# A change to a kernel

A Trainium2 kernel in raw Bass. Each change is traced through the code before it is run; then its result is given, and at the end why.

## The inputs

From the reference program:

~~~python
kernel_name = 'mk_recurrent_d1_jaxref_r8_56b3d5'
~~~

The reference program's inputs, by name, type and shape:

~~~text
L0_attn_inputs: float32 [16, 512, 128]
L0_attn_W_rkv: float32 [128, 384]
L0_attn_b_rkv: float32 [384]
L0_attn_W_o: float32 [128, 128]
L0_attn_b_o: float32 [128]
L0_attn_nu_log: float32 [128]
L0_attn_gamma_log: float32 [128]
L0_ffn_weight: float32 [128, 128]
L0_ffn_bias: float32 [128]
~~~

## The kernel

This version passes the check below.

~~~python
import concourse.bass as bass
from concourse import mybir
from contextlib import ExitStack
def build(nc, x_in, w_rkv, b_rkv, w_o, b_o, nu_log, gamma_log, w_ffn, b_ffn, out):
    f32, fp8 = mybir.dt.float32, mybir.dt.float8e4
    ALU, ACT, AX = mybir.AluOpType, mybir.ActivationFunctionType, mybir.AxisListType
    SEQS, L, D = x_in.shape
    P = 128
    TPP = L // P
    W = TPP * D
    GS = 4
    NG = SEQS // GS
    TILES = GS * TPP
    QB = 32
    BPS = W // QB
    BPW = D // QB
    FP6_MAX = 7.5
    EPS_LN, EPS_SCALE, EPS_DEN = 1e-5, 1e-30, 1e-6
    FP8_SHIFT = 64.0
    DEN_SCALE = 2.0 ** -32
    LN_EXP_SET, SILU_TANH_SET = 6, 18
    x_v = x_in.rearrange("s (p j) f -> p s (j f)", j=TPP)
    out_v = out.rearrange("s (p j) f -> p s (j f)", j=TPP)
    ctx = ExitStack()
    with ctx:
        def sb(name, shape, dt=f32):
            return ctx.enter_context(nc.sbuf_tensor(name, shape, dt))
        def ps(name):
            return ctx.enter_context(nc.psum_tensor(name, [P, W], f32))
        def sem(name):
            return ctx.enter_context(nc.semaphore(name))
        x_all = sb("x_all", [P, SEQS * W])
        xnT_all = sb("xnT_all", [P, SEQS * W])
        xdT_all = sb("xdT_all", [P, SEQS * W])
        stats = sb("stats", [P, TILES, 6])
        mean2 = sb("mean2", [P, TILES])
        negmean = sb("negmean", [P, TILES])
        mdiff = sb("mdiff", [P, TILES])
        m2 = sb("m2", [P, TILES])
        var = sb("var", [P, TILES])
        rstd = sb("rstd", [P, TILES])
        xn = sb("xn", [P, GS, W])
        absmax = sb("absmax", [P, GS * BPS])
        scale = sb("scale", [P, GS * BPS])
        iscale = sb("iscale", [P, GS * BPS])
        q = sb("q", [P, GS, W], fp8)
        xd = sb("xd", [P, GS, W])
        k = sb("k", [P, GS, W])
        kv = sb("kv", [P, GS, W])
        num = sb("num", [P, GS, W])
        den = sb("den", [P, GS, W])
        recept = sb("recept", [P, GS, W])
        gate = sb("gate", [P, GS, W])
        gated = sb("gated", [P, GS, W])
        wrkv_sb = sb("wrkv_sb", [P, 3 * D])
        wo_sb = sb("wo_sb", [P, D])
        wos_sb = sb("wos_sb", [P, D])
        wf_sb = sb("wf_sb", [P, D])
        wq = sb("wq", [P, D], fp8)
        wd = sb("wd", [P, D])
        wdT = sb("wdT", [P, D])
        wmax = sb("wmax", [P, BPW])
        wscale = sb("wscale", [P, BPW])
        wiscale = sb("wiscale", [P, BPW])
        ident = sb("ident", [P, P])
        cols = sb("cols", [P, 7])
        b_r, b_k, b_v, b_oc, b_f, nu, gl = (cols[:, c:c + 1] for c in range(7))
        half_br = sb("half_br", [P, 1])
        nu_gl = sb("nu_gl", [P, 1])
        exp_nu = sb("exp_nu", [P, 1])
        lam = sb("lam", [P, 1])
        gam1 = sb("gam1", [P, 1])
        gam = sb("gam", [P, 1])
        eps_ln_den = sb("eps_ln_den", [P, 1])
        minus_half = sb("minus_half", [P, TILES])
        xnT_ps, xdT_ps, k_ps, v_ps = ps("xnT_ps"), ps("xdT_ps"), ps("k_ps"), ps("v_ps")
        r_ps, z_ps, s_ps, o_ps = ps("r_ps"), ps("z_ps"), ps("s_ps"), ps("o_ps")
        w_loaded = sem("w_loaded")
        cols_loaded = sem("cols_loaded")
        ident_zero = sem("ident_zero")
        ident_ready = sem("ident_ready")
        consts_ready = sem("consts_ready")
        nu_gl_ready = sem("nu_gl_ready")
        exps_ready = sem("exps_ready")
        wd_ready = sem("wd_ready")
        wdT_done = sem("wdT_done")
        wdT_ready = sem("wdT_ready")
        wos_ready = sem("wos_ready")
        wchain = sem("wchain")
        act_chain = sem("act_chain")
        x_first = [sem(f"x_first{s}") for s in range(GS)]
        x_loaded = sem("x_loaded")
        stored = sem("stored")
        stats_done = sem("stats_done")
        moments = sem("moments")
        var_ready = sem("var_ready")
        rstd_ready = sem("rstd_ready")
        xn_ready = sem("xn_ready")
        absmax_ready = sem("absmax_ready")
        scale_ready = sem("scale_ready")
        iscale_ready = sem("iscale_ready")
        q_ready = sem("q_ready")
        xd_ready = sem("xd_ready")
        xnT_done = sem("xnT_done")
        xdT_done = sem("xdT_done")
        xnT_ready = sem("xnT_ready")
        xdT_ready = sem("xdT_ready")
        k_done = sem("k_done")
        v_done = sem("v_done")
        r_done = sem("r_done")
        z_done = sem("z_done")
        s_done = sem("s_done")
        o_done = sem("o_done")
        k_ready = sem("k_ready")
        kv_ready = sem("kv_ready")
        y2_ready = sem("y2_ready")
        y1_ready = sem("y1_ready")
        den_ready = sem("den_ready")
        num_ready = sem("num_ready")
        ln_ready = sem("ln_ready")
        inv_ready = sem("inv_ready")
        ratio_ready = sem("ratio_ready")
        recept_ready = sem("recept_ready")
        gate_ready = sem("gate_ready")
        mixed_ready = sem("mixed_ready")
        gated_ready = sem("gated_ready")
        result_ready = sem("result_ready")
        block = ctx.enter_context(nc.Block())
        def seq(g, s):
            return bass.ds(g * (GS * W) + s * W, W)
        def blocks(ap):
            return ap.rearrange("p (b i) -> p b i", i=QB)
        def spread(ap):
            n = ap.shape[1]
            return ap.rearrange("p (b i) -> p b i", i=1).to_broadcast([P, n, QB])
        @block.sync
        def _(sp):
            for s in range(GS):
                sp.dma_start(x_all[:, s * W:(s + 1) * W], x_v[:, s, :]).then_inc(x_first[s], 16)
            for g in range(1, NG):
                sp.dma_start(x_all[:, g * GS * W:(g + 1) * GS * W].rearrange("p (s n) -> p s n", s=GS),
                             x_v[:, g * GS:(g + 1) * GS, :]).then_inc(x_loaded, 16)
                sp.wait_ge(x_loaded, g * 16)
            with sp.Fori(0, NG) as g:
                for s in range(GS):
                    sp.wait_ge(result_ready, g * GS + (s + 1))
                    sp.dma_start(out_v[:, bass.ds(g * GS + s, 1), :].rearrange("p s n -> p (s n)"),
                                 x_all[:, seq(g, s)]).then_inc(stored, 16)
            sp.wait_ge(stored, SEQS * 16)
        @block.gpsimd
        def _(pool):
            nc.gpsimd.memset(ident[:, :], 0.0).then_inc(ident_zero, 1)
            nc.gpsimd.memset(minus_half[:, :], -0.5).then_inc(ident_zero, 1)
            pool.wait_ge(ident_zero, 2)
            nc.gpsimd.affine_select(out=ident[:, :], in_=ident[:, :], compare_op=ALU.not_equal, fill=1.0, base=0,
                                    pattern=[[-1, P]], channel_multiplier=1).then_inc(ident_ready, 1)
            def inv_std(g):
                pool.wait_ge(var_ready, g + 1)
                nc.gpsimd.tensor_tensor(rstd[:, :], var[:, :], minus_half[:, :], ALU.pow).then_inc(rstd_ready, 1)
            def dequantise(g):
                pool.wait_ge(ident_ready, 1)
                pool.wait_ge(q_ready, g + 1)
                nc.gpsimd.tensor_tensor(blocks(xd[:, :, :].rearrange("p s n -> p (s n)")),
                                        blocks(q[:, :, :].rearrange("p s n -> p (s n)")),
                                        spread(scale[:, :]), ALU.mult).then_inc(xd_ready, 1)
            def ratios(g):
                for s in range(GS):
                    pool.wait_ge(num_ready, g * GS + (s + 1))
                    pool.wait_ge(inv_ready, g * GS + (s + 1))
                    nc.gpsimd.tensor_tensor(num[:, s, :], num[:, s, :], den[:, s, :], ALU.mult)\
                        .then_inc(ratio_ready, 1)
            inv_std(0)
            dequantise(0)
            with pool.Fori(0, NG - 1) as g:
                inv_std(g + 1)
                ratios(g)
                dequantise(g + 1)
            ratios(NG - 1)
        @block.vector
        def _(dve):
            def statistics(g):
                for j in range(TILES):
                    if type(g) is int:
                        if j % TPP == 0:
                            dve.wait_ge(x_first[j // TPP], 16)
                    elif j == 0:
                        dve.wait_ge(x_loaded, g * 16)
                    ins = nc.vector.bn_stats(stats[:, j, :], x_all[:, bass.ds(g * (GS * W) + j * D, D)])
                ins.then_inc(stats_done, 1)
                dve.wait_ge(stats_done, g + 1)
                nc.vector.tensor_tensor(mdiff[:, :], stats[:, :, 1], stats[:, :, 4], ALU.subtract)\
                    .then_inc(moments, 1)
                nc.vector.tensor_tensor(m2[:, :], stats[:, :, 2], stats[:, :, 5], ALU.add).then_inc(moments, 1)
                nc.vector.tensor_tensor(mean2[:, :], stats[:, :, 1], stats[:, :, 4], ALU.add).then_inc(moments, 1)
                dve.wait_ge(moments, g * 5 + 1)
                nc.vector.scalar_tensor_tensor(mdiff[:, :], mdiff[:, :], D / 4.0, mdiff[:, :], ALU.mult, ALU.mult)\
                    .then_inc(moments, 1)
                dve.wait_ge(moments, g * 5 + 3)
                nc.vector.tensor_scalar(negmean[:, :], mean2[:, :], -0.5, None, ALU.mult)
                dve.wait_ge(moments, g * 5 + 4)
                nc.vector.tensor_tensor(m2[:, :], m2[:, :], mdiff[:, :], ALU.add).then_inc(moments, 1)
                dve.wait_ge(moments, g * 5 + 5)
                nc.vector.tensor_scalar(var[:, :], m2[:, :], 1.0 / D, EPS_LN, ALU.mult, ALU.add)\
                    .then_inc(var_ready, 1)
            def normalise(g):
                dve.wait_ge(rstd_ready, g + 1)
                for j in range(TILES):
                    c = j % TPP
                    nc.vector.tensor_scalar(xn[:, j // TPP, c * D:(c + 1) * D],
                                            x_all[:, bass.ds(g * (GS * W) + j * D, D)],
                                            negmean[:, j:j + 1], rstd[:, j:j + 1], ALU.add, ALU.mult)\
                        .then_inc(xn_ready, 1)
            def quantise(g):
                dve.wait_ge(xn_ready, (g + 1) * TILES)
                nc.vector.tensor_reduce(absmax[:, :], xn[:, :, :].rearrange("p s (b i) -> p (s b) i", i=QB), AX.X,
                                        ALU.max, apply_absolute_value=True).then_inc(absmax_ready, 1)
                dve.wait_ge(absmax_ready, g + 1)
                nc.vector.tensor_scalar(scale[:, :], absmax[:, :], FP8_SHIFT / FP6_MAX, FP8_SHIFT * EPS_SCALE,
                                        ALU.mult, ALU.max).then_inc(scale_ready, 1)
                dve.wait_ge(scale_ready, g + 1)
                nc.vector.reciprocal(iscale[:, :], scale[:, :]).then_inc(iscale_ready, 1)
                dve.wait_ge(x_first[0], 16)
                dve.wait_ge(iscale_ready, g + 1)
                for s in range(GS):
                    ins = nc.vector.tensor_tensor(blocks(q[:, s, :]), blocks(xn[:, s, :]),
                                            spread(iscale[:, s * BPS:(s + 1) * BPS]), ALU.mult, saturate=False)
                ins.then_inc(q_ready, 1)
            def mix(g, s):
                n = g * GS + (s + 1)
                dve.wait_ge(k_ready, n)
                dve.wait_ge(v_done, n)
                nc.vector.scalar_tensor_tensor(kv[:, s, :], v_ps[:, :], b_v, k[:, s, :], ALU.add, ALU.mult)\
                    .then_inc(kv_ready, 1)
                nc.vector.tensor_tensor_scan(den[:, s, :], lam[:, 0:1].to_broadcast([P, W]), k[:, s, :], 0.0,
                                             ALU.mult, ALU.add).then_inc(y2_ready, 1)
                dve.wait_ge(kv_ready, n)
                nc.vector.tensor_tensor_scan(num[:, s, :], lam[:, 0:1].to_broadcast([P, W]), kv[:, s, :], 0.0,
                                             ALU.mult, ALU.add).then_inc(y1_ready, 1)
                dve.wait_ge(y2_ready, n)
                nc.vector.scalar_tensor_tensor(den[:, s, :], k[:, s, :], gam[:, 0:1], den[:, s, :],
                                               ALU.mult, ALU.add).then_inc(den_ready, 1)
                dve.wait_ge(y1_ready, n)
                nc.vector.scalar_tensor_tensor(num[:, s, :], kv[:, s, :], gam[:, 0:1], num[:, s, :],
                                               ALU.mult, ALU.add).then_inc(num_ready, 1)
            def receive(g, s):
                n = g * GS + (s + 1)
                dve.wait_ge(recept_ready, n)
                dve.wait_ge(ratio_ready, n)
                nc.vector.scalar_tensor_tensor(num[:, s, :], recept[:, s, :], 1.0, num[:, s, :], ALU.add, ALU.mult)\
                    .then_inc(mixed_ready, 1)
            def gating(g, s):
                n = g * GS + (s + 1)
                dve.wait_ge(gate_ready, n)
                dve.wait_ge(s_done, n)
                nc.vector.scalar_tensor_tensor(gated[:, s, :], s_ps[:, :], b_oc, gate[:, s, :], ALU.add, ALU.mult)\
                    .then_inc(gated_ready, 1)
            def residual(g, s):
                dve.wait_ge(o_done, g * GS + (s + 1))
                nc.vector.tensor_tensor(x_all[:, seq(g, s)], o_ps[:, :], x_all[:, seq(g, s)], ALU.add)\
                    .then_inc(result_ready, 1)
            def gates(g):
                for i in range(GS + 2):
                    if i < GS:
                        receive(g, i)
                    if 0 <= i - 1 < GS:
                        gating(g, i - 1)
                    if 0 <= i - 2 < GS:
                        residual(g, i - 2)
            statistics(0)
            nc.vector.memset(eps_ln_den[:, :], EPS_DEN * DEN_SCALE).then_inc(consts_ready, 1)
            dve.wait_ge(cols_loaded, 7 * 16)
            nc.vector.tensor_tensor(nu_gl[:, :], nu, gl, ALU.add).then_inc(nu_gl_ready, 1)
            nc.vector.tensor_scalar(half_br[:, :], b_r, 0.5, None, ALU.mult).then_inc(consts_ready, 1)
            normalise(0)
            quantise(0)
            dve.wait_ge(exps_ready, 1)
            nc.vector.tensor_scalar(gam[:, :], gam1[:, :], -1.0, None, ALU.add).then_inc(consts_ready, 1)
            dve.wait_ge(w_loaded, 3 * 16)
            nc.vector.tensor_scalar(wos_sb[:, :], wo_sb[:, :], 0.5 * DEN_SCALE, None, ALU.mult)\
                .then_inc(wos_ready, 1)
            nc.vector.tensor_reduce(wmax[:, :], blocks(wf_sb[:, :]), AX.X, ALU.max, apply_absolute_value=True)\
                .then_inc(wchain, 1)
            dve.wait_ge(wchain, 1)
            nc.vector.tensor_scalar(wscale[:, :], wmax[:, :], FP8_SHIFT / FP6_MAX, FP8_SHIFT * EPS_SCALE,
                                    ALU.mult, ALU.max).then_inc(wchain, 1)
            dve.wait_ge(wchain, 2)
            nc.vector.reciprocal(wiscale[:, :], wscale[:, :]).then_inc(wchain, 1)
            dve.wait_ge(wchain, 3)
            nc.vector.tensor_tensor(blocks(wq[:, :]), blocks(wf_sb[:, :]), spread(wiscale[:, :]), ALU.mult, saturate=False)\
                .then_inc(wchain, 1)
            dve.wait_ge(wchain, 4)
            nc.vector.tensor_tensor(blocks(wd[:, :]), blocks(wq[:, :]), spread(wscale[:, :]), ALU.mult)\
                .then_inc(wd_ready, 1)
            dve.wait_ge(exps_ready, 2)
            dve.wait_ge(consts_ready, 3)
            with dve.Fori(0, NG - 1) as g:
                for s in range(GS):
                    mix(g, s)
                    if s == 1:
                        statistics(g + 1)
                normalise(g + 1)
                quantise(g + 1)
                gates(g)
            for s in range(GS):
                mix(NG - 1, s)
            gates(NG - 1)
        @block.scalar
        def _(act):
            def load_set(n):
                act.add_instruction(mybir.InstLoadActFuncSet(
                    name=nc.get_next_instruction_name(), engine=mybir.EngineType.Activation, act_func_set_id=n,
                    ins=[], outs=[]))
            for i, (dst, src) in enumerate((
                    (b_r, b_rkv[0:D]), (b_k, b_rkv[D:2 * D]), (b_v, b_rkv[2 * D:3 * D]), (b_oc, b_o), (b_f, b_ffn),
                    (nu, nu_log), (gl, gamma_log))):
                act.dma_start(dst, src.rearrange("(p a) -> p a", a=1)).then_inc(cols_loaded, 16)
            act.dma_start(wrkv_sb[:, :], w_rkv).then_inc(w_loaded, 16)
            act.dma_start(wo_sb[:, :], w_o).then_inc(w_loaded, 16)
            act.dma_start(wf_sb[:, :], w_ffn).then_inc(w_loaded, 16)
            load_set(LN_EXP_SET)
            act.wait_ge(nu_gl_ready, 1)
            nc.scalar.activation(gam1[:, :], nu_gl[:, :], ACT.Exp).then_inc(exps_ready, 1)
            nc.scalar.activation(exp_nu[:, :], nu, ACT.Exp).then_inc(act_chain, 1)
            act.wait_ge(act_chain, 1)
            nc.scalar.activation(lam[:, :], exp_nu[:, :], ACT.Exp, scale=-1.0).then_inc(exps_ready, 1)
            act.wait_ge(consts_ready, 2)
            def evacuate(g):
                for s in range(GS):
                    n = g * GS + (s + 1)
                    act.wait_ge(xnT_done, n)
                    nc.scalar.activation(xnT_all[:, seq(g, s)], xnT_ps[:, :], ACT.Copy).then_inc(xnT_ready, 1)
                    act.wait_ge(xdT_done, n)
                    nc.scalar.activation(xdT_all[:, seq(g, s)], xdT_ps[:, :], ACT.Copy).then_inc(xdT_ready, 1)
            def keys(g, s):
                act.wait_ge(k_done, g * GS + (s + 1))
                nc.scalar.activation(k[:, s, :], k_ps[:, :], ACT.Exp, bias=b_k).then_inc(k_ready, 1)
            def reciprocals(g, s):
                n = g * GS + (s + 1)
                act.wait_ge(den_ready, n)
                nc.scalar.activation(den[:, s, :], den[:, s, :], ACT.Ln, bias=eps_ln_den[:, 0:1], scale=DEN_SCALE)\
                    .then_inc(ln_ready, 1)
                act.wait_ge(ln_ready, n)
                nc.scalar.activation(den[:, s, :], den[:, s, :], ACT.Exp, scale=-1.0).then_inc(inv_ready, 1)
            def mix(g):
                for s in range(GS + 1):
                    if s < GS:
                        keys(g, s)
                    if s:
                        reciprocals(g, s - 1)
            def gates(g):
                load_set(SILU_TANH_SET)
                for s in range(GS):
                    n = g * GS + (s + 1)
                    act.wait_ge(r_done, n)
                    nc.scalar.activation(recept[:, s, :], r_ps[:, :], ACT.Tanh, bias=half_br[:, 0:1], scale=0.5)\
                        .then_inc(recept_ready, 1)
                    act.wait_ge(z_done, n)
                    nc.scalar.activation(gate[:, s, :], z_ps[:, :], ACT.Silu, bias=b_f).then_inc(gate_ready, 1)
            act.wait_ge(wdT_done, 1)
            nc.scalar.activation(wdT[:, :], o_ps[:, 0:D], ACT.Copy).then_inc(wdT_ready, 1)
            evacuate(0)
            with act.Fori(0, NG - 1) as g:
                mix(g)
                gates(g)
                evacuate(g + 1)
                load_set(LN_EXP_SET)
            mix(NG - 1)
            gates(NG - 1)
        @block.tensor
        def _(pe):
            def transposed(bank):
                return bank[:, :].rearrange("f (p j) -> f p j", j=TPP)
            def transposes(g):
                for s in range(GS):
                    n = g * GS + (s + 1)
                    pe.wait_ge(xn_ready, g * TILES + (s + 1) * TPP)
                    if s:
                        pe.wait_ge(xnT_ready, n - 1)
                    for j in range(TPP):
                        ins = nc.tensor.transpose(transposed(xnT_ps)[:, :, j], xn[:, s, j * D:(j + 1) * D], ident[:, :])
                    ins.then_inc(xnT_done, 1)
                    pe.wait_ge(xd_ready, g + 1)
                    if s:
                        pe.wait_ge(xdT_ready, n - 1)
                    for j in range(TPP):
                        ins = nc.tensor.transpose(transposed(xdT_ps)[:, :, j], xd[:, s, j * D:(j + 1) * D], ident[:, :])
                    ins.then_inc(xdT_done, 1)
            def keys_values(g, s):
                n = g * GS + (s + 1)
                pe.wait_ge(xnT_ready, n)
                if s:
                    pe.wait_ge(k_ready, n - 1)
                nc.tensor.matmul(k_ps[:, :], wrkv_sb[:, D:2 * D], xnT_all[:, seq(g, s)], start=True, stop=True)\
                    .then_inc(k_done, 1)
                if s:
                    pe.wait_ge(kv_ready, n - 1)
                nc.tensor.matmul(v_ps[:, :], wrkv_sb[:, 2 * D:3 * D], xnT_all[:, seq(g, s)], start=True, stop=True)\
                    .then_inc(v_done, 1)
            def gates_in(g, s):
                n = g * GS + (s + 1)
                if s:
                    pe.wait_ge(recept_ready, n - 1)
                nc.tensor.matmul(r_ps[:, :], wrkv_sb[:, 0:D], xnT_all[:, seq(g, s)], start=True, stop=True)\
                    .then_inc(r_done, 1)
                pe.wait_ge(xdT_ready, n)
                if s:
                    pe.wait_ge(gate_ready, n - 1)
                nc.tensor.matmul(z_ps[:, :], wdT[:, :], xdT_all[:, seq(g, s)], start=True, stop=True)\
                    .then_inc(z_done, 1)
            def project(g, s):
                n = g * GS + (s + 1)
                pe.wait_ge(mixed_ready, n)
                if s:
                    pe.wait_ge(gated_ready, n - 1)
                nc.tensor.matmul(s_ps[:, :], wos_sb[:, :], num[:, s, :], start=True, stop=True).then_inc(s_done, 1)
            def untranspose(g, s):
                n = g * GS + (s + 1)
                pe.wait_ge(gated_ready, n)
                if s:
                    pe.wait_ge(result_ready, n - 1)
                for j in range(TPP):
                    ins = nc.tensor.transpose(o_ps[:, j * D:(j + 1) * D],
                                              gated[:, s, :].rearrange("f (p j) -> f p j", j=TPP)[:, :, j], ident[:, :])
                ins.then_inc(o_done, 1)
            def gates_out(g):
                for s in range(GS + 1):
                    if s < GS:
                        project(g, s)
                    if s:
                        untranspose(g, s - 1)
            pe.wait_ge(ident_ready, 1)
            pe.wait_ge(wd_ready, 1)
            nc.tensor.transpose(o_ps[:, 0:D], wd[:, :], ident[:, :]).then_inc(wdT_done, 1)
            transposes(0)
            pe.wait_ge(w_loaded, 3 * 16)
            pe.wait_ge(wos_ready, 1)
            pe.wait_ge(wdT_ready, 1)
            with pe.Fori(0, NG - 1) as g:
                for s in range(GS):
                    keys_values(g, s)
                for s in range(GS):
                    gates_in(g, s)
                transposes(g + 1)
                gates_out(g)
            for s in range(GS):
                keys_values(NG - 1, s)
            for s in range(GS):
                gates_in(NG - 1, s)
            gates_out(NG - 1)
_INS = ["L0_attn_inputs", "L0_attn_W_rkv", "L0_attn_b_rkv", "L0_attn_W_o", "L0_attn_b_o", "L0_attn_nu_log",
        "L0_attn_gamma_log", "L0_ffn_weight", "L0_ffn_bias"]
_OUTS = [((16, 512, 128), "float32")]
def kernel(**inputs):
    import numpy as _np
    import concourse.bacc as _bacc
    from concourse import mybir as _mybir
    from concourse.bass_utils import run_bass_kernel_spmd as _run
    nc = _bacc.Bacc("TRN2", target_bir_lowering=False, num_devices=1)
    arrays, args = {}, []
    for name in _INS:
        a = _np.ascontiguousarray(inputs[name])
        arrays[f"in_{name}_dram"] = a
        args.append(nc.dram_tensor(f"in_{name}_dram", a.shape, _mybir.dt.from_np(a.dtype), kind="ExternalInput").ap())
    for i, (shape, dtype) in enumerate(_OUTS):
        dt = _mybir.dt.from_np(_np.dtype(dtype))
        args.append(nc.dram_tensor(f"out_{i}_dram", shape, dt, kind="ExternalOutput").ap())
    build(nc, *args)
    r = _run(nc, [arrays], core_ids=[0])
    got = tuple(r.results[0][f"out_{i}_dram"] for i in range(len(_OUTS)))
    return got[0]
~~~

## The check

Each version is built for the chip and then run in the instruction-level simulator with its race detector on. The run must end, and the outputs must be finite and agree with the reference within bounds. A version can fail by a data race, a semaphore race, a deadlock, NaN or inf, wrong values, a read of memory that it has not written, or a refusal by the build. The simulator fills memory that was never written with NaN and refuses most reads of bytes that still belong to an earlier tile.

## Change 1, to the kernel above

~~~diff
--- before.py
+++ after.py
@@ -39,6 +39,7 @@
         m2 = sb("m2", [P, TILES])
         var = sb("var", [P, TILES])
         rstd = sb("rstd", [P, TILES])
+        shift = sb("shift", [P, TILES])
         xn = sb("xn", [P, GS, W])
         absmax = sb("absmax", [P, GS * BPS])
         scale = sb("scale", [P, GS * BPS])
@@ -49,9 +50,9 @@
         kv = sb("kv", [P, GS, W])
         num = sb("num", [P, GS, W])
         den = sb("den", [P, GS, W])
+        mixed = sb("mixed", [P, GS, W])
         recept = sb("recept", [P, GS, W])
         gate = sb("gate", [P, GS, W])
-        gated = sb("gated", [P, GS, W])
         wrkv_sb = sb("wrkv_sb", [P, 3 * D])
         wo_sb = sb("wo_sb", [P, D])
         wos_sb = sb("wos_sb", [P, D])
@@ -95,6 +96,7 @@
         moments = sem("moments")
         var_ready = sem("var_ready")
         rstd_ready = sem("rstd_ready")
+        shift_ready = sem("shift_ready")
         xn_ready = sem("xn_ready")
         absmax_ready = sem("absmax_ready")
         scale_ready = sem("scale_ready")
@@ -157,25 +159,37 @@
             def inv_std(g):
                 pool.wait_ge(var_ready, g + 1)
                 nc.gpsimd.tensor_tensor(rstd[:, :], var[:, :], minus_half[:, :], ALU.pow).then_inc(rstd_ready, 1)
+                pool.wait_ge(rstd_ready, g + 1)
+                nc.gpsimd.tensor_tensor(shift[:, :], negmean[:, :], rstd[:, :], ALU.mult).then_inc(shift_ready, 1)
             def dequantise(g):
                 pool.wait_ge(ident_ready, 1)
                 pool.wait_ge(q_ready, g + 1)
                 nc.gpsimd.tensor_tensor(blocks(xd[:, :, :].rearrange("p s n -> p (s n)")),
                                         blocks(q[:, :, :].rearrange("p s n -> p (s n)")),
                                         spread(scale[:, :]), ALU.mult).then_inc(xd_ready, 1)
-            def ratios(g):
-                for s in range(GS):
-                    pool.wait_ge(num_ready, g * GS + (s + 1))
-                    pool.wait_ge(inv_ready, g * GS + (s + 1))
-                    nc.gpsimd.tensor_tensor(num[:, s, :], num[:, s, :], den[:, s, :], ALU.mult)\
-                        .then_inc(ratio_ready, 1)
+            def ratio(g, s, first=False):
+                n = g * GS + (s + 1)
+                pool.wait_ge(inv_ready, n)
+                pool.wait_ge(num_ready, n)
+                if not first:
+                    pool.wait_ge(s_done, n - GS)
+                nc.gpsimd.tensor_tensor(mixed[:, s, :], num[:, s, :], den[:, s, :], ALU.mult).then_inc(ratio_ready, 1)
+            def step(g, first=False, last=False):
+                if not last:
+                    inv_std(g + 1)
+                if not first:
+                    ratio(g - 1, GS - 1, first=type(g) is int and g == 1)
+                for s in range(GS - 1):
+                    ratio(g, s, first)
+                if not last:
+                    dequantise(g + 1)
             inv_std(0)
             dequantise(0)
-            with pool.Fori(0, NG - 1) as g:
-                inv_std(g + 1)
-                ratios(g)
-                dequantise(g + 1)
-            ratios(NG - 1)
+            step(0, first=True)
+            with pool.Fori(1, NG - 1) as g:
+                step(g)
+            step(NG - 1, last=True)
+            ratio(NG - 1, GS - 1)
         @block.vector
         def _(dve):
             def statistics(g):
@@ -202,33 +216,30 @@
                 dve.wait_ge(moments, g * 5 + 5)
                 nc.vector.tensor_scalar(var[:, :], m2[:, :], 1.0 / D, EPS_LN, ALU.mult, ALU.add)\
                     .then_inc(var_ready, 1)
-            def normalise(g):
-                dve.wait_ge(rstd_ready, g + 1)
-                for j in range(TILES):
-                    c = j % TPP
-                    nc.vector.tensor_scalar(xn[:, j // TPP, c * D:(c + 1) * D],
-                                            x_all[:, bass.ds(g * (GS * W) + j * D, D)],
-                                            negmean[:, j:j + 1], rstd[:, j:j + 1], ALU.add, ALU.mult)\
-                        .then_inc(xn_ready, 1)
-            def quantise(g):
-                dve.wait_ge(xn_ready, (g + 1) * TILES)
-                nc.vector.tensor_reduce(absmax[:, :], xn[:, :, :].rearrange("p s (b i) -> p (s b) i", i=QB), AX.X,
-                                        ALU.max, apply_absolute_value=True).then_inc(absmax_ready, 1)
-                dve.wait_ge(absmax_ready, g + 1)
+            def block_maxima(g, s):
+                dve.wait_ge(xn_ready, g * GS + (s + 1))
+                nc.vector.tensor_reduce(absmax[:, s * BPS:(s + 1) * BPS], blocks(xn[:, s, :]), AX.X, ALU.max,
+                                        apply_absolute_value=True).then_inc(absmax_ready, 1)
+            def block_scales(g):
+                dve.wait_ge(absmax_ready, (g + 1) * GS)
                 nc.vector.tensor_scalar(scale[:, :], absmax[:, :], FP8_SHIFT / FP6_MAX, FP8_SHIFT * EPS_SCALE,
                                         ALU.mult, ALU.max).then_inc(scale_ready, 1)
+            def inverse_scales(g):
                 dve.wait_ge(scale_ready, g + 1)
                 nc.vector.reciprocal(iscale[:, :], scale[:, :]).then_inc(iscale_ready, 1)
+            def quantise(g):
                 dve.wait_ge(x_first[0], 16)
                 dve.wait_ge(iscale_ready, g + 1)
                 for s in range(GS):
                     ins = nc.vector.tensor_tensor(blocks(q[:, s, :]), blocks(xn[:, s, :]),
-                                            spread(iscale[:, s * BPS:(s + 1) * BPS]), ALU.mult, saturate=False)
+                                                  spread(iscale[:, s * BPS:(s + 1) * BPS]), ALU.mult, saturate=False)
                 ins.then_inc(q_ready, 1)
-            def mix(g, s):
+            def mix(g, s, first=False):
                 n = g * GS + (s + 1)
                 dve.wait_ge(k_ready, n)
                 dve.wait_ge(v_done, n)
+                if not first:
+                    dve.wait_ge(ratio_ready, n - GS)
                 nc.vector.scalar_tensor_tensor(kv[:, s, :], v_ps[:, :], b_v, k[:, s, :], ALU.add, ALU.mult)\
                     .then_inc(kv_ready, 1)
                 nc.vector.tensor_tensor_scan(den[:, s, :], lam[:, 0:1].to_broadcast([P, W]), k[:, s, :], 0.0,
@@ -246,33 +257,58 @@
                 n = g * GS + (s + 1)
                 dve.wait_ge(recept_ready, n)
                 dve.wait_ge(ratio_ready, n)
-                nc.vector.scalar_tensor_tensor(num[:, s, :], recept[:, s, :], 1.0, num[:, s, :], ALU.add, ALU.mult)\
+                nc.vector.scalar_tensor_tensor(mixed[:, s, :], recept[:, s, :], 1.0, mixed[:, s, :], ALU.add, ALU.mult)\
                     .then_inc(mixed_ready, 1)
             def gating(g, s):
                 n = g * GS + (s + 1)
                 dve.wait_ge(gate_ready, n)
                 dve.wait_ge(s_done, n)
-                nc.vector.scalar_tensor_tensor(gated[:, s, :], s_ps[:, :], b_oc, gate[:, s, :], ALU.add, ALU.mult)\
+                nc.vector.scalar_tensor_tensor(gate[:, s, :], s_ps[:, :], b_oc, gate[:, s, :], ALU.add, ALU.mult)\
                     .then_inc(gated_ready, 1)
             def residual(g, s):
                 dve.wait_ge(o_done, g * GS + (s + 1))
                 nc.vector.tensor_tensor(x_all[:, seq(g, s)], o_ps[:, :], x_all[:, seq(g, s)], ALU.add)\
                     .then_inc(result_ready, 1)
-            def gates(g):
-                for i in range(GS + 2):
-                    if i < GS:
-                        receive(g, i)
-                    if 0 <= i - 1 < GS:
-                        gating(g, i - 1)
-                    if 0 <= i - 2 < GS:
-                        residual(g, i - 2)
+            def step(g, first=False, last=False):
+                mix(g, 0, first)
+                if not last:
+                    statistics(g + 1)
+                if not first:
+                    receive(g - 1, 0)
+                mix(g, 1, first)
+                if not first:
+                    receive(g - 1, 1)
+                    gating(g - 1, 0)
+                mix(g, 2, first)
+                if not first:
+                    receive(g - 1, 2)
+                    residual(g - 1, 0)
+                    gating(g - 1, 1)
+                if not last:
+                    block_maxima(g + 1, 0)
+                    block_maxima(g + 1, 1)
+                mix(g, 3, first)
+                if not first:
+                    receive(g - 1, 3)
+                    residual(g - 1, 1)
+                    gating(g - 1, 2)
+                if not last:
+                    block_maxima(g + 1, 2)
+                    block_maxima(g + 1, 3)
+                    block_scales(g + 1)
+                if not first:
+                    residual(g - 1, 2)
+                    gating(g - 1, 3)
+                if not last:
+                    inverse_scales(g + 1)
+                    quantise(g + 1)
+                if not first:
+                    residual(g - 1, 3)
             statistics(0)
             nc.vector.memset(eps_ln_den[:, :], EPS_DEN * DEN_SCALE).then_inc(consts_ready, 1)
             dve.wait_ge(cols_loaded, 7 * 16)
             nc.vector.tensor_tensor(nu_gl[:, :], nu, gl, ALU.add).then_inc(nu_gl_ready, 1)
             nc.vector.tensor_scalar(half_br[:, :], b_r, 0.5, None, ALU.mult).then_inc(consts_ready, 1)
-            normalise(0)
-            quantise(0)
             dve.wait_ge(exps_ready, 1)
             nc.vector.tensor_scalar(gam[:, :], gam1[:, :], -1.0, None, ALU.add).then_inc(consts_ready, 1)
             dve.wait_ge(w_loaded, 3 * 16)
@@ -291,19 +327,24 @@
             dve.wait_ge(wchain, 4)
             nc.vector.tensor_tensor(blocks(wd[:, :]), blocks(wq[:, :]), spread(wscale[:, :]), ALU.mult)\
                 .then_inc(wd_ready, 1)
+            for s in range(GS):
+                block_maxima(0, s)
+            block_scales(0)
+            inverse_scales(0)
+            quantise(0)
             dve.wait_ge(exps_ready, 2)
             dve.wait_ge(consts_ready, 3)
-            with dve.Fori(0, NG - 1) as g:
-                for s in range(GS):
-                    mix(g, s)
-                    if s == 1:
-                        statistics(g + 1)
-                normalise(g + 1)
-                quantise(g + 1)
-                gates(g)
-            for s in range(GS):
-                mix(NG - 1, s)
-            gates(NG - 1)
+            step(0, first=True)
+            with dve.Fori(1, NG - 1) as g:
+                step(g)
+            step(NG - 1, last=True)
+            for i in range(GS + 2):
+                if i < GS:
+                    receive(NG - 1, i)
+                if 0 <= i - 1 < GS:
+                    gating(NG - 1, i - 1)
+                if 0 <= i - 2 < GS:
+                    residual(NG - 1, i - 2)
         @block.scalar
         def _(act):
             def load_set(n):
@@ -324,75 +365,109 @@
             act.wait_ge(act_chain, 1)
             nc.scalar.activation(lam[:, :], exp_nu[:, :], ACT.Exp, scale=-1.0).then_inc(exps_ready, 1)
             act.wait_ge(consts_ready, 2)
-            def evacuate(g):
-                for s in range(GS):
-                    n = g * GS + (s + 1)
-                    act.wait_ge(xnT_done, n)
-                    nc.scalar.activation(xnT_all[:, seq(g, s)], xnT_ps[:, :], ACT.Copy).then_inc(xnT_ready, 1)
-                    act.wait_ge(xdT_done, n)
-                    nc.scalar.activation(xdT_all[:, seq(g, s)], xdT_ps[:, :], ACT.Copy).then_inc(xdT_ready, 1)
+            def normalise(g, s):
+                act.wait_ge(shift_ready, g + 1)
+                for j in range(TPP):
+                    t = s * TPP + j
+                    ins = nc.scalar.activation(xn[:, s, j * D:(j + 1) * D],
+                                               x_all[:, bass.ds(g * (GS * W) + t * D, D)], ACT.Identity,
+                                               bias=shift[:, t:t + 1], scale=rstd[:, t:t + 1])
+                ins.then_inc(xn_ready, 1)
+            def copy_xnT(g, s):
+                act.wait_ge(xnT_done, g * GS + (s + 1))
+                nc.scalar.activation(xnT_all[:, seq(g, s)], xnT_ps[:, :], ACT.Copy).then_inc(xnT_ready, 1)
+            def copy_xdT(g, s):
+                act.wait_ge(xdT_done, g * GS + (s + 1))
+                nc.scalar.activation(xdT_all[:, seq(g, s)], xdT_ps[:, :], ACT.Copy).then_inc(xdT_ready, 1)
             def keys(g, s):
                 act.wait_ge(k_done, g * GS + (s + 1))
                 nc.scalar.activation(k[:, s, :], k_ps[:, :], ACT.Exp, bias=b_k).then_inc(k_ready, 1)
-            def reciprocals(g, s):
+            def reciprocal(g, s):
                 n = g * GS + (s + 1)
                 act.wait_ge(den_ready, n)
                 nc.scalar.activation(den[:, s, :], den[:, s, :], ACT.Ln, bias=eps_ln_den[:, 0:1], scale=DEN_SCALE)\
                     .then_inc(ln_ready, 1)
                 act.wait_ge(ln_ready, n)
                 nc.scalar.activation(den[:, s, :], den[:, s, :], ACT.Exp, scale=-1.0).then_inc(inv_ready, 1)
-            def mix(g):
-                for s in range(GS + 1):
-                    if s < GS:
-                        keys(g, s)
-                    if s:
-                        reciprocals(g, s - 1)
-            def gates(g):
-                load_set(SILU_TANH_SET)
+            def gates(g, s):
+                n = g * GS + (s + 1)
+                act.wait_ge(r_done, n)
+                nc.scalar.activation(recept[:, s, :], r_ps[:, :], ACT.Tanh, bias=half_br[:, 0:1], scale=0.5)\
+                    .then_inc(recept_ready, 1)
+                act.wait_ge(z_done, n)
+                nc.scalar.activation(gate[:, s, :], z_ps[:, :], ACT.Silu, bias=b_f).then_inc(gate_ready, 1)
+            def step(g, first=False, last=False):
+                if not first:
+                    load_set(SILU_TANH_SET)
                 for s in range(GS):
-                    n = g * GS + (s + 1)
-                    act.wait_ge(r_done, n)
-                    nc.scalar.activation(recept[:, s, :], r_ps[:, :], ACT.Tanh, bias=half_br[:, 0:1], scale=0.5)\
-                        .then_inc(recept_ready, 1)
-                    act.wait_ge(z_done, n)
-                    nc.scalar.activation(gate[:, s, :], z_ps[:, :], ACT.Silu, bias=b_f).then_inc(gate_ready, 1)
+                    if not first:
+                        gates(g - 1, s)
+                    copy_xdT(g, s)
+                if not first:
+                    load_set(LN_EXP_SET)
+                    reciprocal(g - 1, 3)
+                keys(g, 2)
+                reciprocal(g, 0)
+                if not last:
+                    for s in range(GS):
+                        normalise(g + 1, s)
+                reciprocal(g, 1)
+                keys(g, 3)
+                if not last:
+                    for s in range(GS):
+                        copy_xnT(g + 1, s)
+                    keys(g + 1, 0)
+                reciprocal(g, 2)
+                if not last:
+                    keys(g + 1, 1)
             act.wait_ge(wdT_done, 1)
             nc.scalar.activation(wdT[:, :], o_ps[:, 0:D], ACT.Copy).then_inc(wdT_ready, 1)
-            evacuate(0)
-            with act.Fori(0, NG - 1) as g:
-                mix(g)
-                gates(g)
-                evacuate(g + 1)
-                load_set(LN_EXP_SET)
-            mix(NG - 1)
-            gates(NG - 1)
+            for s in range(GS):
+                normalise(0, s)
+                if s:
+                    copy_xnT(0, s - 1)
+            keys(0, 0)
+            copy_xnT(0, GS - 1)
+            keys(0, 1)
+            step(0, first=True)
+            with act.Fori(1, NG - 1) as g:
+                step(g)
+            step(NG - 1, last=True)
+            reciprocal(NG - 1, GS - 1)
+            load_set(SILU_TANH_SET)
+            for s in range(GS):
+                gates(NG - 1, s)
         @block.tensor
         def _(pe):
             def transposed(bank):
                 return bank[:, :].rearrange("f (p j) -> f p j", j=TPP)
-            def transposes(g):
-                for s in range(GS):
-                    n = g * GS + (s + 1)
-                    pe.wait_ge(xn_ready, g * TILES + (s + 1) * TPP)
-                    if s:
-                        pe.wait_ge(xnT_ready, n - 1)
-                    for j in range(TPP):
-                        ins = nc.tensor.transpose(transposed(xnT_ps)[:, :, j], xn[:, s, j * D:(j + 1) * D], ident[:, :])
-                    ins.then_inc(xnT_done, 1)
-                    pe.wait_ge(xd_ready, g + 1)
-                    if s:
-                        pe.wait_ge(xdT_ready, n - 1)
-                    for j in range(TPP):
-                        ins = nc.tensor.transpose(transposed(xdT_ps)[:, :, j], xd[:, s, j * D:(j + 1) * D], ident[:, :])
-                    ins.then_inc(xdT_done, 1)
-            def keys_values(g, s):
+            def transpose_xn(g, s):
+                n = g * GS + (s + 1)
+                pe.wait_ge(xn_ready, n)
+                if type(n) is not int or n > 1:
+                    pe.wait_ge(xnT_ready, n - 1)
+                for j in range(TPP):
+                    ins = nc.tensor.transpose(transposed(xnT_ps)[:, :, j], xn[:, s, j * D:(j + 1) * D], ident[:, :])
+                ins.then_inc(xnT_done, 1)
+            def transpose_xd(g, s):
+                n = g * GS + (s + 1)
+                pe.wait_ge(xd_ready, g + 1)
+                if type(n) is not int or n > 1:
+                    pe.wait_ge(xdT_ready, n - 1)
+                for j in range(TPP):
+                    ins = nc.tensor.transpose(transposed(xdT_ps)[:, :, j], xd[:, s, j * D:(j + 1) * D], ident[:, :])
+                ins.then_inc(xdT_done, 1)
+            def keys(g, s):
                 n = g * GS + (s + 1)
                 pe.wait_ge(xnT_ready, n)
-                if s:
+                if type(n) is not int or n > 1:
                     pe.wait_ge(k_ready, n - 1)
                 nc.tensor.matmul(k_ps[:, :], wrkv_sb[:, D:2 * D], xnT_all[:, seq(g, s)], start=True, stop=True)\
                     .then_inc(k_done, 1)
-                if s:
+            def values(g, s):
+                n = g * GS + (s + 1)
+                pe.wait_ge(xnT_ready, n)
+                if type(n) is not int or n > 1:
                     pe.wait_ge(kv_ready, n - 1)
                 nc.tensor.matmul(v_ps[:, :], wrkv_sb[:, 2 * D:3 * D], xnT_all[:, seq(g, s)], start=True, stop=True)\
                     .then_inc(v_done, 1)
@@ -412,7 +487,7 @@
                 pe.wait_ge(mixed_ready, n)
                 if s:
                     pe.wait_ge(gated_ready, n - 1)
-                nc.tensor.matmul(s_ps[:, :], wos_sb[:, :], num[:, s, :], start=True, stop=True).then_inc(s_done, 1)
+                nc.tensor.matmul(s_ps[:, :], wos_sb[:, :], mixed[:, s, :], start=True, stop=True).then_inc(s_done, 1)
             def untranspose(g, s):
                 n = g * GS + (s + 1)
                 pe.wait_ge(gated_ready, n)
@@ -420,33 +495,68 @@
                     pe.wait_ge(result_ready, n - 1)
                 for j in range(TPP):
                     ins = nc.tensor.transpose(o_ps[:, j * D:(j + 1) * D],
-                                              gated[:, s, :].rearrange("f (p j) -> f p j", j=TPP)[:, :, j], ident[:, :])
+                                              gate[:, s, :].rearrange("f (p j) -> f p j", j=TPP)[:, :, j], ident[:, :])
                 ins.then_inc(o_done, 1)
-            def gates_out(g):
-                for s in range(GS + 1):
-                    if s < GS:
-                        project(g, s)
-                    if s:
-                        untranspose(g, s - 1)
+            def step(g, first=False, last=False):
+                for s in range(GS):
+                    if not first:
+                        gates_in(g - 1, s)
+                    if s == 0:
+                        values(g, 1)
+                    transpose_xd(g, s)
+                if not first:
+                    project(g - 1, 0)
+                keys(g, 2)
+                values(g, 2)
+                if not last:
+                    transpose_xn(g + 1, 0)
+                if not first:
+                    project(g - 1, 1)
+                    untranspose(g - 1, 0)
+                keys(g, 3)
+                values(g, 3)
+                if not last:
+                    transpose_xn(g + 1, 1)
+                    transpose_xn(g + 1, 2)
+                    transpose_xn(g + 1, 3)
+                if not first:
+                    project(g - 1, 2)
+                    untranspose(g - 1, 1)
+                if not last:
+                    keys(g + 1, 0)
+                    values(g + 1, 0)
+                if not first:
+                    project(g - 1, 3)
+                    untranspose(g - 1, 2)
+                if not last:
+                    keys(g + 1, 1)
+                if not first:
+                    untranspose(g - 1, 3)
             pe.wait_ge(ident_ready, 1)
             pe.wait_ge(wd_ready, 1)
             nc.tensor.transpose(o_ps[:, 0:D], wd[:, :], ident[:, :]).then_inc(wdT_done, 1)
-            transposes(0)
             pe.wait_ge(w_loaded, 3 * 16)
             pe.wait_ge(wos_ready, 1)
             pe.wait_ge(wdT_ready, 1)
-            with pe.Fori(0, NG - 1) as g:
-                for s in range(GS):
-                    keys_values(g, s)
-                for s in range(GS):
-                    gates_in(g, s)
-                transposes(g + 1)
-                gates_out(g)
             for s in range(GS):
-                keys_values(NG - 1, s)
-            for s in range(GS):
-                gates_in(NG - 1, s)
-            gates_out(NG - 1)
+                transpose_xn(0, s)
+                if s == 0:
+                    keys(0, 0)
+                    values(0, 0)
+            keys(0, 1)
+            step(0, first=True)
+            with pe.Fori(1, NG - 1) as g:
+                step(g)
+            step(NG - 1, last=True)
+            for s in range(GS + 1):
+                if s < GS:
+                    if s == 0:
+                        gates_in(NG - 1, s)
+                    if s + 1 < GS:
+                        gates_in(NG - 1, s + 1)
+                    project(NG - 1, s)
+                if s:
+                    untranspose(NG - 1, s - 1)
 _INS = ["L0_attn_inputs", "L0_attn_W_rkv", "L0_attn_b_rkv", "L0_attn_W_o", "L0_attn_b_o", "L0_attn_nu_log",
         "L0_attn_gamma_log", "L0_ffn_weight", "L0_ffn_bias"]
 _OUTS = [((16, 512, 128), "float32")]
~~~

### Trace

1. The diff, hunk by hunk.
- Buffers: `shift` [P, 16] and `mixed` (8 KiB per partition) are added and `gated` (8 KiB) is dropped. Semaphore `shift_ready` is added.
- Pool: `inv_std` also makes `shift = negmean * rstd`. `ratio` writes `mixed`. `step(0)` is peeled, then comes `Fori(1, NG - 1)`, then `step(NG - 1)`.
- Vector: `normalise` leaves, and `quantise` is split into maxima, scales, inverse and quantise. `mix` gains a `ratio_ready` wait. `step(g)` interleaves group g's mix with group g-1's gates, and `step(0)` is peeled with a Python integer.
- Scalar: `normalise` arrives, with `shift` as bias and `rstd` as scale. The copies of xnT and xdT are split, and `step` is peeled.
- Tensor: transposes, keys and values become separate helpers, and `gate` replaces `gated`.
- Sizes: W = 512, TPP = 4, GS = 4, NG = 4, TILES = 16. `statistics` and the sync block are untouched.

2. Does Pool read a finished `negmean`? The writer `nc.vector.tensor_scalar(negmean[:, :], mean2[:, :], -0.5, ...)` carries no increment. The later `var` instruction on the same queue increments `var_ready`, and Pool waits `var_ready, g + 1`. The Trainium skill's PSUM page calls the VectorE queue strict FIFO, and its VectorE page says the next op does not start until the pipe empties unless it is not held. Two waits on `moments` also separate the two. The `negmean` write sits before the wait for `g * 5 + 4`, and the `m2` add after it increments to `g * 5 + 5`, so `var` is two instructions later. The operands are all SBUF, which Pool can reach. No fault is found here.

3. Reuse of `rstd`, `shift` and `xn`. `inv_std(g+1)` follows `statistics(g+1)`, which follows `quantise(g)` on Vector. That in turn waited, through `block_maxima(g, 3)`, for `xn_ready` of all of group g, so Scalar has finished reading `rstd` and `shift`. `normalise(g+1)` overwrites `xn` after every `copy_xnT(g, s)`, so the Tensor readers are done. The Vector readers of `xn` precede the `var_ready` that leads to `shift_ready`. These are ordered.

4. `xn_ready` now counts one per sequence: `ins.then_inc(xn_ready, 1)` follows the `for j` loop. `transpose_xn` waits n = g*4+s+1 and `block_maxima` waits the same, so the counts agree.

5. Who orders the load of group 1 before it is read? Sync issues the first four DMAs into x_all columns 0..2047, each with its own `x_first[s]`. It then loads group 1 into columns 2048..4095 with `.then_inc(x_loaded, 16)`. A reader of group 1 therefore needs `x_loaded >= 16`.

The unchanged code in `statistics` is:
`if type(g) is int: if j % TPP == 0: dve.wait_ge(x_first[j // TPP], 16)`
`elif j == 0: dve.wait_ge(x_loaded, g * 16)`.

Before the change only `statistics(0)` had an integer; groups 1 to 3 came from the loop as register expressions and took the `elif`. After it, Vector calls `step(0, first=True)`, and that calls `statistics(g + 1)` with g + 1 = 1, a Python int. The first branch is taken. At j = 0, 4, 8 and 12 it waits `x_first[0..3] >= 16`, already met by group 0's loads. The `bn_stats` then read x_all from column 1*2048 + j*128, which is group 1. No wait on `x_loaded` is emitted.

6. Does another wait close this by transitivity? Vector's earlier waits are on `x_first`, `moments`, `cols_loaded`, `exps_ready`, `w_loaded`, `wchain`, `rstd`-derived `xn_ready`, `k_ready`, `v_done` and others. Only Vector itself waits on `x_loaded` outside Sync. Sync waits on `x_loaded` but increments nothing that the compute engines see; its later DMAs increment only `stored`. The weight DMAs on the Scalar queue are separate transfers, and `w_loaded` says nothing of Sync's. Even the `x_first` counts do not cover the fifth DMA, which Sync issues after those four. Nothing orders the write of columns 2048..4095 with these reads.

7. The same gap reaches Scalar. `normalise(1, s)` in `step(0)` waits `shift_ready, 2`, which descends from those same `bn_stats`, so its reads of `x_all` group 1 are unordered too. In the loop, g = 1 gives `statistics(2)` with a register and a wait for 32, and g = 2 gives a wait for 48. The last step calls none. Only group 1 is exposed.

8. Could a deadlock come earlier? First trips:
- Tensor `transpose_xn(0,0)` needs xn_ready 1; Scalar `normalise(0,0)` gives it. `keys(0,0)` needs xnT_ready 1, from `copy_xnT(0,0)` after `normalise(0,1)`.
- `values(0,1)` needs kv_ready 1, from `mix(0,0)` after `quantise(0)`. Scalar's `copy_xdT(0,0)` follows.
- `transpose_xn(1,0)` before `keys(0,3)` needs xn_ready 5. Scalar reaches it after `keys(0,2)` and `reciprocal(0,0)`, both fed. Pool's `inv_std(1)` stands before `ratio(0,0)`.

The prologue and step 0 move on. In step 1, `mix(1,3)` needs ratio_ready 4; Pool's `ratio(0,3)` needs inv_ready 4 from `reciprocal(0,3)`, which Scalar issues after the gates of group 0. That is fed by `gates_in(0, s)`. No cycle is found.

9. Other buffers. `ratio(0,3)` inside `Fori` at g = 1 waits `s_done >= 0`, which is harmless. `k` is rewritten by `keys(g+1, s)` after `reciprocal(g, s)` waited `den_ready`. `mixed` is rewritten only after `s_done, n - GS`. `gate` is updated in place, and Tensor's in-order `untranspose(g-1, 3)` precedes the next z matmuls. `o_ps` in `untranspose(g,0)` is guarded by `gated_ready`, since Vector ran `residual(g-1,3)` first. `Identity` is among the cheap functions that the ScalarE page puts in every set.

10. Weighing. The one fault is the unordered access to x_all group 1: the Sync DMA writes and Vector's `bn_stats` in `statistics(1)` read, then Scalar's `normalise(1, s)`. It holds on every schedule, because the wait is absent at build time. The DMA may well land in time, so the values could come out right, but the race detector has no edge. The forecast is a data race.

Verdict before the run: it fails with a data race (chance of passing: 5 in 100).

### Result

The version failed with a data race.

~~~text
RaceCondition: Single-core race (core 0)
READ(x_all) without proper synchronization with prior op WRITE(x_all) that updates x_loaded to 16, but this READ only waited on x_loaded >= 0. The prior op is SDMA packets on HWDGE queue of SP (qSPDynamicHW) engines 0,1,2,3,4,5,6,7,8,9,10,11,12,13,14,15 (#4 on engine 0).
Prior Instruction I-56 :  SP DMACopy out=[dt.float32@x_all_set+2048:[[8192, 128], [512, 4], [1, 512]]] in=[dt.float32@in_L0_attn_inputs_dram_set+262144:[[512, 128], [65536, 4], [1, 512]]] queue=qSPDynamicHW mode=Copy oob_is_err=True cce_op=AluOpType.bypass single_packet=False ant_dge_precooked=True  update:S[x_loaded]+=16
Current Instruction I-313 : DVE BNStats wait:S[x_first0]>=16 out=[dt.float32@stats_set:[[96, 128], [1, 6]]] in=[dt.float32@x_all_set+2048:[[8192, 128], [1, 128]]] 
~~~

## Why change 1 failed

Another version passed the same check. Against the failing version:

~~~diff
--- before.py
+++ after.py
@@ -194,7 +194,7 @@
         def _(dve):
             def statistics(g):
                 for j in range(TILES):
-                    if type(g) is int:
+                    if type(g) is int and g == 0:
                         if j % TPP == 0:
                             dve.wait_ge(x_first[j // TPP], 16)
                     elif j == 0:
~~~

`statistics` chooses its wait by Python type: `if type(g) is int:` waits on `x_first[j // TPP]`, and only `elif j == 0:` waits on `x_loaded`. In the earlier passing kernel this was enough. Only `statistics(0)` got an integer, and groups 1 to 3 came from `dve.Fori`, so they took the `x_loaded` wait.

The change peels `step(0, first=True)`, which calls `statistics(g + 1)` with the integer 1. The first branch emits `x_first` waits that group 0's loads already satisfy. `bn_stats` at j = 0 then reads `x_all` from column 1 * 2048 + 0 = 2048. That is the area written by I-56, the group 1 DMA that raises `x_loaded` to 16. I-313 carries only `S[x_first0]>=16`, so the message counts its `x_loaded` wait as 0.

The repair's `if type(g) is int and g == 0:` sends g = 1 to the `elif`, which waits `x_loaded >= 16` before the first read. That is a real cure.

The deciding rule is the DMA page's: only a DMA's full increment means that all its data has landed, and the counts of the earlier `x_first` DMAs say nothing of the group 1 load. A chip could therefore read stale bytes; whether the early-issued load would in practice arrive in time was not run.

The trace in hindsight. The forecast was right, and by the true cause. Step 5 decided it: the peeled call makes g + 1 a Python integer, so no `x_loaded` wait is emitted.

Step 6 contains one false sentence: it says that Sync "increments nothing that the compute engines see; its later DMAs increment only `stored`". After waiting for 16, Sync still loads groups 2 and 3, and those DMAs raise `x_loaded` to 32 and 48, which Vector waits for in `statistics(2)` and `statistics(3)`. The conclusion stands, because Vector emits no wait on `x_loaded` in `step(0)`.

The further `normalise(1, s)` reads named in step 7 descend from the same missing wait, and the repaired version orders them through `var_ready` and `shift_ready`. That version's pass agrees with the closures of steps 2, 3, 8 and 9 in the simulator only.

To carry over. When a loop's first trip is peeled with a Python integer, check every helper that branches on `type(g) is int`, including calls with g + 1. Confirm that the branch now taken still waits on the semaphore of the DMA that writes the group being read.
